# A change to a kernel

A Trainium2 kernel in raw Bass. Each change is traced through the code before it is run; then its result is given, and at the end why.

## The inputs

From the reference program:

~~~python
kernel_name = 'mk_adj_resnorm_d2_adj_r2_2f5a1f'
_drawn_inputs = setup_inputs
def setup_inputs(seed: int=0):
    np.random.seed(seed)
    _w = jnp.asarray
    def _rec_inputs():
        import jax
        import jax.numpy as jnp
        _gk = jax.random.key(seed)
        x = -9.806e-05 + 1 * jax.random.normal(jax.random.fold_in(_gk, 1), (4096, 64), jnp.float32)
        _a = jax.random.bernoulli(jax.random.fold_in(_gk, 2), 0.000488281, (4096, 4096))
        _a = jnp.logical_or(_a, jnp.swapaxes(_a, -1, -2))
        _a = jnp.logical_or(_a, jnp.eye(4096, dtype=bool))
        adj = _a.astype(jnp.int32)
        return (x, adj)
    x, adj = _rec_inputs()
    def _L0_gnn_setup():
        import jax, jax.numpy as jnp
        import numpy as np
        N = 4096
        D = 64
        NEG_INF = -9000000000000000.0
        LEAKY_SLOPE = 0.01
        key = jax.random.key(seed)
        k1, k2, k3 = jax.random.split(key, 3)
        h = jax.random.normal(k1, (N, D), dtype=jnp.float32)
        adj = jax.random.randint(k2, (N, N), 0, 2, dtype=jnp.int32)
        bound = float(np.sqrt(6.0 / (2 * D + 1)))
        a = jax.random.uniform(k3, (2 * D, 1), dtype=jnp.float32, minval=-bound, maxval=bound)
        return {'h': h, 'adj': adj, 'a': a}
    _L0_gnn_all = _L0_gnn_setup()
    _L0_gnn_in = {k: v for k, v in _L0_gnn_all.items() if k in ('a',)}
    del _L0_gnn_all
    def _L1_gnn_setup():
        import jax, jax.numpy as jnp
        import numpy as np
        ALPHA = 0.2
        NEG_INF = -9000000000000000.0
        key = jax.random.key(seed)
        k1, k2, k3, k4 = jax.random.split(key, 4)
        N, F_IN, F_OUT = (512, 64, 64)
        h = jax.random.normal(k1, (N, F_IN), dtype=jnp.float32)
        adj = jax.random.randint(k2, (N, N), 0, 2, dtype=jnp.int32)
        lim_W = 1.414 * np.sqrt(6.0 / (F_IN + F_OUT))
        W = jax.random.uniform(k3, (F_IN, F_OUT), minval=-lim_W, maxval=lim_W, dtype=jnp.float32)
        lim_a = 1.414 * np.sqrt(6.0 / (2 * F_OUT + 1))
        a = jax.random.uniform(k4, (2 * F_OUT, 1), minval=-lim_a, maxval=lim_a, dtype=jnp.float32)
        return {'h': h, 'adj': adj, 'W': W, 'a': a}
    _L1_gnn_all = _L1_gnn_setup()
    _L1_gnn_in = {k: v for k, v in _L1_gnn_all.items() if k in ('W', 'a')}
    del _L1_gnn_all
    return {'x': x, 'adj': adj, 'L0_gnn_a': _L0_gnn_in['a'], 'L1_gnn_W': _L1_gnn_in['W'], 'L1_gnn_a': _L1_gnn_in['a']}
def setup_inputs(seed=0):
    import zlib
    import numpy as np
    out = dict(_drawn_inputs(seed))
    spreads = {}
    factors = {}
    for name, (base, spread) in spreads.items():
        noise = np.random.default_rng([zlib.crc32(name.encode()), seed]).standard_normal(out[name].shape)
        drawn = base * np.exp(spread * noise) if base else spread * noise
        out[name] = jnp.asarray(drawn.astype(out[name].dtype))
    for name, factor in factors.items():
        out[name] = (out[name] * factor).astype(out[name].dtype)
    return out
~~~

## The kernel

This version passes the check below. Parts that the changes do not touch are left out, as marked.

~~~python
from contextlib import ExitStack
import concourse.bass as bass
from concourse import mybir
P = 128
N = 4096
F = 64
NQ = 8
TI = 4
KB = 8
NB = 4
ROWS = TI * P
KP = 2
NU = KB // KP
UW = KP * P
FD = F + 1
PD = F + 2
SPLIT = 3
WC = SPLIT * FD
SR = 8
MR = 4
SLOPE = (0.01, 0.2)
# ... lines 22 to 31 left out
LEAD = 2
LOOKS = (3, 5, 6)
LATE_LOOKS = (2, 4, 5, 6, 3)
# ... lines 35 to 41 stand in the diff
AX = mybir.AxisListType
F32 = mybir.dt.float32
BF16 = mybir.dt.bfloat16
# ... lines 45 to 51 left out
def fast_attention(nc, x, adj, a0, w1, a1, x1_dram, out, flag, stored):
    with ExitStack() as ctx:
        def sb(name, shape, dt):
            return ctx.enter_context(nc.sbuf_tensor(name, shape, dt))
        def ps(name, shape, dt):
            return ctx.enter_context(nc.psum_tensor(name, shape, dt))
        def sem(name):
            return ctx.enter_context(nc.semaphore(name))
        mask_t = sb("mask_t", [P, NQ, NU, TI * P], U32)
# ... lines 61 to 67 left out
        val = sb("val", [P, KB * NB, FD], F32)
        split = sb("split", [P, 2, NB, 2, 2, FD], F32)
        x_chunks = sb("x_chunks", [P, NQ * TI, F], F32)
# ... lines 71 to 74 left out
        ident = sb("ident", [P, P], F32)
        ones = sb("ones", [P, 1], F32)
        share = sb("share", [P, 1], F32)
        att1 = sb("att1", [F, 2], F32)
        proj = sb("proj", [P, 2, PD], F32)
# ... lines 80 to 85 stand in the diff
        acol = sb("acol", [P, 2, 2, NQ, TI], F32)
        stat = sb("stat", [P, 2], F32)
        gst = sb("gst", [2, 4], F32)
# ... lines 89 to 93 left out
        lone = sb("lone", [P, TI], F32)
        small = sb("small", [P, 6, TI], F32)
        bst = sb("bst", [P, TI, 6], F32)
# ... lines 97 to 103 stand in the diff
        wt = xout[0:F, :, :].rearrange("p t d -> p (t d)")[:, 0:P]
        acc = [ps(f"acc{t}", [P, 512], F32) for t in range(TI)]
        tb = ps("tb", [P, TI, P], F32)
        pg = ps("pg", [P, 512], F32)
        srcb = ps("srcb", [P, 2, 512], F32)
# ... lines 109 to 114 stand in the diff
        ones_set = sem("ones_set")
        ident_zero = sem("ident_zero")
        ident_set = sem("ident_set")
        ones_col = sem("ones_col")
        proj_zero = sem("proj_zero")
        wt_turned = sem("wt_turned")
        wt_copied = sem("wt_copied")
# ... lines 122 to 128 stand in the diff
        d_set = sem("d_set")
        looked = sem("looked")
        packed = sem("packed")
# ... lines 132 to 144 left out
        dcen_set = sem("dcen_set")
        b_set = sem("b_set")
# ... lines 147 to 179 left out
        out_end = sem("out_end")
        adj_v = adj.rearrange("(q p t) (u j) -> q u p t j", t=TI, p=P, u=NU)
# ... lines 182 to 188 stand in the diff
            return wmov[:, layer].rearrange("p (g b) c -> p g b c", b=NB)[:, i]
        def top_of(i):
            return parts_of(i).rearrange("p b s r c -> p (b s r c)").bitcast(BF16)\
                .rearrange("p (b s r c h) -> p b s r c h", b=NB, s=2, r=2, h=2)[:, :, :, :, :, 1]
# ... lines 193 to 195 left out
        mask_pairs = mask_t[:, :, :, :].rearrange("p q u i -> p (q u) i")
# ... lines 197 to 215 left out
        def is_first(q):
            return isinstance(q, int) and q == 0
        def is_second(q):
            return isinstance(q, int) and q == 1
# ... lines 220 to 240 left out
        def pair_ahead(layer, q, k):
            if layer == 1 or k % KP or is_last(q) and k == KB - KP or is_first(q) and k < KB - KP:
                return None
            return next_pair(q, k // KP)
        def mask_at(block):
# ... lines 246 to 257 stand in the diff
            return layer, q - 1, NQ * layer + q - 1
        def multiply(eng, ops, layer, i):
            n = NQ * layer + i
            g = i
            cs = slice(NB * g, NB * g + NB)
# ... lines 263 to 266 left out
            eng.wait_ge(b_set, b_lots(layer, g))
# ... lines 268 to 270 left out
            ops.tensor_tensor(parts_of(i)[:, :, :, 0, :], val[:, cs, :].unsqueeze(2).broadcast_to([P, NB, 2, FD]),
                              bcol[:, :, cs].rearrange("p s b -> p b s").unsqueeze(3).broadcast_to([P, NB, 2, FD]),
                              ALU.mult).then_inc(w_prod, 1)
        def epilogue_sums(eng, ops, layer, q, Q):
# ... lines 275 to 287 left out
            ops.tensor_tensor(num, num, tmp, ALU.add).then_inc(done, 1)
        def epilogue_empty_rows(eng, ops, layer, q, Q):
# ... lines 290 to 295 left out
            ops.tensor_tensor(den, num[:, :, F], zero_row, ALU.add).then_inc(done, 1)
            eng.wait_ge(mean_set, layer + 1)
            ops.tensor_tensor(tmpf, wide(zero_row, F), meanv[:, :].unsqueeze(1)
                                    .broadcast_to([P, TI, F]), ALU.mult).then_inc(done, 1)
            eng.wait_ge(done, base + 6)
            ops.tensor_tensor(numf, numf, tmpf, ALU.add).then_inc(done, 1)
        def epilogue_divide(eng, ops, layer, q, Q):
# ... lines 303 to 306 left out
            ops.tensor_tensor(numf, numf, wide(rden, F), ALU.mult).then_inc(done, 1)
            eng.wait_ge(done, base + 8)
            if layer == 1:
# ... lines 310 to 316 left out
                ops.tensor_scalar(tmpf, tmpf, -1.0, None, ALU.add).then_inc(done, 1)
                eng.wait_ge(done, base + 11)
                ops.tensor_tensor(numf, numf, tmpf, ALU.add).then_inc(done, 1)
                eng.wait_ge(done, base + 12)
            if layer == 0:
                ops.tensor_tensor(numf, numf, val[:, TI * q:TI * q + TI, 0:F], ALU.add).then_inc(done, 1)
            else:
                eng.wait_ge(res_landed, 16 * (q + 1))
                ops.tensor_tensor(numf, numf, resid[:, :, :], ALU.add).then_inc(done, 1)
        def epilogue_norm(eng, ops, layer, q, Q):
# ... lines 327 to 330 left out
            ops.tensor_scalar(var, mv[:, :, 1], EPS, None, ALU.add).then_inc(done, 1)
# ... lines 332 to 335 left out
        def epilogue_end(eng, ops, layer, q, Q):
# ... lines 337 to 345 left out
            ops.tensor_tensor(xout[:, :, :], numf, wide(rstd, F), ALU.mult).then_inc(done, 1)
        block = ctx.enter_context(nc.Block())
        @block.sync
# ... lines 349 to 354 stand in the diff
                sp.dma_start(att1[:, 1 - i:2 - i], a1[i * F:(i + 1) * F, :]).then_inc(w_landed, 16)
            def store(layer, q):
                sp.wait_ge(pdone[layer], EPI[layer] * (q + 1))
                sp.dma_start((x1_v if layer == 0 else out_v)[q], xout[:, :, :].rearrange("p t d -> p (t d)"))\
                    .then_inc(stored, 16)
            def load_resid(q):
                if later(q):
                    sp.wait_ge(pdone[1], EPI[1] * q - 4)
                sp.wait_ge(stored, 16 * NQ)
                sp.dma_start(resid[:, :, :].rearrange("p t d -> p (t d)"), x1_v[q]).then_inc(res_landed, 16)
# ... lines 365 to 369 left out
            all_supertiles(sp, body)
            sp.wait_ge(out_end, 1)
            sp.dma_start(out_v[NQ - 1], xout[:, :, :].rearrange("p t d -> p (t d)")).then_inc(stored, 16)
        @block.gpsimd
        def _(pool):
# ... lines 375 to 388 stand in the diff
                elif later(q):
                    pool.wait_ge(packed, pairs(q - 1, u))
# ... lines 391 to 418 stand in the diff
                done = before(layer, q)
                stages = {0: epilogue_sums, 1: epilogue_empty_rows, 2: epilogue_divide, 4: epilogue_norm,
                          5: epilogue_end}
                loads = {0: (0,), 3: (1,), 5: (2,), 6: (3,)} if layer == 0 and not (is_first(q) or is_last(q)) else {}
                groups = {}
                if layer == 0 and not (is_first(q) or is_second(q) or is_third(q)):
# ... lines 425 to 448 left out
            def add_values(g):
                pool.wait_ge(grp_set, 3 * g + 1)
                v = val[:, NB * g:NB * g + NB, 0:F]
                if g == 0:
                    nc.gpsimd.tensor_tensor(vsum[:, :, :], v[:, 0:2], v[:, 2:4], ALU.add).then_inc(val_summed, 1)
# ... lines 454 to 467 left out
            nc.gpsimd.tensor_tensor(lone_mean, wide(lone[:, :], F), meanv[:, :].unsqueeze(1).broadcast_to([P, TI, F]),
                                    ALU.mult).then_inc(lone_mean_set, 1)
            pool.wait_ge(var_end, 1)
            nc.gpsimd.tensor_tensor(rstd, var, mhalf, ALU.pow).then_inc(rstd_end, 1)
        @block.scalar
        def _(act):
# ... lines 474 to 499 stand in the diff
                if odd:
                    even_out(b, b_lots(1, g) - 1, g)
            def exps_of_s(layer, q0, q1):
                act.wait_ge(scen_set, s_lots(layer, q0))
                for side, scale in ((0, 1 - SLOPE[layer]), (1, SLOPE[layer] - 1)):
                    nc.scalar.activation(acol[:, layer, side, q0:q1, :].rearrange("p q t -> p (q t)"),
                                         scen[:, side, TI * q0:TI * q1], ACT.Exp, scale=scale).then_inc(a_set, 1)
            def keep_parts(layer, i):
                n = NQ * layer + i
                w = weights_of(layer, i).rearrange("p b (s c) -> p b s c", s=2)[:, :, :, 0:2 * FD]
                act.wait_ge(w_vec, WEIGH * n + 1)
                nc.scalar.copy(w, top_of(i).rearrange("p b s r c -> p b s (r c)")).then_inc(w_act, 1)
            def copy_turned(g):
# ... lines 513 to 516 left out
                nc.scalar.copy(xt[:, :, :], pg[:, 0:TI * F].rearrange("p (h i) -> p h i", i=P)).then_inc(xt_set, 1)
            def group_values(g):
# ... lines 519 to 521 left out
                vv = val[:, :, :].rearrange("p (g b) c -> p g b c", b=NB)
                dd = dcol[:, 1, :].rearrange("p (g b) -> p g b", b=NB)
                nc.scalar.copy(vv[:, g, :, 0:F], v[:, :, 0:F]).then_inc(grp_set, 1)
                nc.scalar.copy(dd[:, g, :], v[:, :, F]).then_inc(grp_set, 1)
                nc.scalar.copy(scol[:, 1, g, :], v[:, :, F + 1]).then_inc(grp_set, 1)
            def elu(q):
                act.wait_ge(pdone[1], EPI[1] * q + 9)
                nc.scalar.activation(tmp[:, :, 0:F], tmp[:, :, 0:F], ACT.Exp).then_inc(elu_exp, 1)
            def compare(layer, q, k):
                Q = NQ * layer + q
                u = KB * Q + k
# ... lines 533 to 539 stand in the diff
                for b in range(NB):
                    c = NB * k + b
                    ins = nc.scalar.activation(neg[:, k % SR, :, b], srcb[:, q % 2, :], ACT.Sign,
                                               bias=dcol[:, layer, c:c + 1])
                ins.then_inc(signs, 1)
            def body(layer, q):
                done = before(layer, q)
                for k in range(KB):
                    if layer == 1 and is_first(q) and k == KB - 1:
# ... lines 549 to 568 stand in the diff
                    if layer == 0 and is_last(q):
                        if k == 4:
                            exps_of_group(q - 2, 1)
                        if k == 5:
                            keep_parts(1, q - 3)
                    if layer == 1 and is_first(q):
# ... lines 575 to 597 left out
            nc.scalar.activation(tmp[:, :, 0:F], tmp[:, :, 0:F], ACT.Exp).then_inc(elu_exp, 1)
        @block.vector
        def _(dve):
            def look(n, made):
                dve.wait_ge(masked, made)
# ... lines 603 to 630 left out
            def find_max(layer, chunks):
                nc.vector.tensor_reduce(stat[:, 0:1], dcol[:, layer, 0:chunks], AX.X, ALU.max).then_inc(stat_set, 1)
            def spread_max(layer):
                dve.wait_ge(stat_turned, layer + 1)
                nc.vector.tensor_reduce(gst[0:1, 0:1], stat_bank(layer)[0:1, 0:P], AX.X, ALU.max).then_inc(gst_set, 1)
            def centre(layer, dst, src):
                dve.wait_ge(cmax_set, layer + 1)
                nc.vector.tensor_scalar(dst, src, cmax[:, layer, 0:1], ABOVE,
                                        ALU.subtract, ALU.min).then_inc(dcen_set, 1)
            def centre_group(g):
                centre(1, by_group(dcen)[:, g], by_group(dcol[:, 1, :])[:, g])
# ... lines 642 to 644 left out
            def clip_s(layer, q0, q1):
                flat, cs = scol[:, layer, q0:q1, :].rearrange("p q t -> p (q t)"), slice(TI * q0, TI * q1)
                nc.vector.tensor_scalar(scen[:, 0, cs], flat, cmax[:, layer, 0:1], 0.0, ALU.add, ALU.min)\
# ... lines 648 to 659 stand in the diff
                nc.vector.tensor_copy(scur[:, :], scol[:, layer, q, :]).then_inc(scur_set, 1)
            def weigh(layer, i):
                n = NQ * layer + i
# ... lines 663 to 671 left out
            def negative(layer, q, k):
# ... lines 673 to 675 left out
                if layer == 0:
                    dve.wait_ge(masked, k + 1 if is_first(q) else pieces(q, m))
# ... lines 678 to 689 left out
            def sum_parts(layer, q, Q, tiles=range(TI)):
# ... lines 691 to 694 left out
                for t in tiles:
# ... lines 696 to 699 left out
                    nc.vector.tensor_reduce(
                        part[:, t, :, :],
                        acc[t][:, 0:2 * WC].rearrange("p (s r c) -> p s c r", s=2, r=SPLIT),
                        AX.X, ALU.add).then_inc(acc_free, 1)
# ... lines 704 to 706 left out
            def take_stats(layer, q, Q):
# ... lines 708 to 710 left out
                dve.wait_ge(bn_part, TI * (Q + 1))
                apart(dve, q)
# ... lines 713 to 719 stand in the diff
                dve.wait_ge(looked, NU * NQ + 1)
                nc.vector.tensor_reduce(strange[:, :], odd[:, :], AX.X, ALU.max).then_inc(limits, 1)
# ... lines 722 to 726 left out
                nc.vector.tensor_reduce(ok[:, 0:1], lim[:, :, :].rearrange("p a b -> p (a b)"), AX.X, ALU.min)\
# ... lines 728 to 730 left out
            def set_flag():
                dve.wait_ge(ok_turned, 1)
                nc.vector.tensor_reduce(ok[0:1, 1:2], pg[0:1, P:2 * P], AX.X, ALU.min).then_inc(ok_set, 1)
                dve.wait_ge(ok_set, 3)
                nc.vector.tensor_scalar(flag[0:1, 0:1], ok[0:1, 1:2], 0.5, None, ALU.is_lt).then_inc(flag_set, 1)
            def take_mean(layer):
                dve.wait_ge(mean_ps, layer + 1)
                shares = pg[:, :] if layer == 0 else pg[:, 0:2 * F]
                nc.vector.tensor_reduce(meanv[:, :], shares.rearrange("p (c f) -> p f c", f=F), AX.X, ALU.add)\
                    .then_inc(mean_set, 1)
            def times(c0, c1, which, out):
# ... lines 742 to 773 stand in the diff
                done = before(1, 0)
                for k in range(KB):
# ... lines 776 to 802 left out
            def body(layer, q):
# ... lines 804 to 808 left out
                for k in range(KB):
# ... lines 810 to 818 left out
                    if layer == 0 and is_first(q) and k < KB - 1:
                        extract_single(k + 1)
                    if pair_ahead(layer, q, k):
                        pack(*pair_ahead(layer, q, k))
                    elif k and pair_ahead(layer, q, k - 1):
# ... lines 824 to 829 stand in the diff
                        if k == 2:
                            take_reciprocal(*done[0:2])
                        if k == 3:
                            take_stats(*done)
                    if layer == 0 and is_third(q) and k in LOOKS:
                        look(LOOKS.index(k), pieces(1, NU - 1))
                    if layer == 1 and not is_first(q):
                        if is_second(q) and k in sorted(LATE_LOOKS[:FEWER]):
                            look(len(LOOKS) + sorted(LATE_LOOKS[:FEWER]).index(k), pieces(NQ - 1, NU - 1))
                        if not (is_second(q) or is_last(q)) and k in LATE_LOOKS:
                            look(5 * q - 10 + len(LOOKS) + FEWER + sorted(LATE_LOOKS).index(k), pieces(NQ - 1, NU - 1))
# ... lines 841 to 844 left out
                    if layer == 1 and is_second(q) and k == 1:
                        take_mean(1)
# ... lines 847 to 870 stand in the diff
                        elif layer == 0:
                            set_scur(NQ, 1, 0)
                    if layer == 0 and is_third(q):
                        if k == 1:
                            dve.wait_ge(grp_set, 3 * CENTRES)
                            find_max(1, NB * CENTRES)
# ... lines 877 to 889 left out
            def finish():
# ... lines 891 to 894 left out
                def sum_tile(t):
# ... lines 896 to 899 left out
                    nc.vector.tensor_reduce(
                        part[:, t, :, :],
                        acc[t][:, 0:2 * WC].rearrange("p (s r c) -> p s c r", s=2, r=SPLIT),
                        AX.X, ALU.add).then_inc(tile_summed, 1)
                def add_sides(t):
                    dve.wait_ge(side_scaled, t + 1)
                    nc.vector.scalar_tensor_tensor(num[:, t, :], part[:, t, 1, :], acol[:, 1, 1, q, t:t + 1],
                                                   num[:, t, :], ALU.mult, ALU.add).then_inc(tile_added, 1)
# ... lines 908 to 916 left out
                nc.vector.tensor_tensor(den, num[:, :, F], lone[:, :], ALU.add).then_inc(rows_end, 1)
                dve.wait_ge(lone_mean_set, 1)
                nc.vector.tensor_tensor(numf, numf, lone_mean, ALU.add).then_inc(rows_end, 1)
# ... lines 920 to 923 left out
                nc.vector.tensor_tensor(numf, numf, wide(rden, F), ALU.mult).then_inc(rows_end, 1)
# ... lines 925 to 927 left out
                nc.vector.scalar_tensor_tensor(numf, numf, 0.0, resid[:, :, :], ALU.max, ALU.add).then_inc(rows_end, 1)
                dve.wait_ge(rows_end, 4)
                dve.wait_ge(elu_exp, NQ)
                nc.vector.scalar_tensor_tensor(numf, tmpf, -1.0, numf, ALU.add, ALU.add).then_inc(rows_end, 1)
                dve.wait_ge(rows_end, 5)
                for t in range(TI):
                    ins = nc.vector.bn_stats(bst[:, t, :], num[:, t, 0:F])
                ins.then_inc(rows_end, 1)
                dve.wait_ge(rows_end, 6)
                for t in range(TI):
                    ins = nc.vector.bn_aggr(mv[:, t, :], bst[:, t, :])
                ins.then_inc(rows_end, 1)
                dve.wait_ge(rows_end, 7)
                nc.vector.tensor_scalar(var, mv[:, :, 1], EPS, None, ALU.add).then_inc(var_end, 1)
# ... lines 942 to 945 left out
                nc.vector.tensor_tensor(xout[:, :, :], numf, wide(rstd, F), ALU.mult).then_inc(out_end, 1)
# ... lines 947 to 949 left out
        def _(pe):
            def turn_words(words, piece):
                if later(piece):
                    pe.wait_ge(masked, piece)
                for t in range(TI):
                    ins = nc.tensor.transpose(tb[:, t, :], words[:, t, :], ident[:, :])
                ins.then_inc(turned, 1)
            def turn_single(k):
                pe.wait_ge(adj_landed[k // KP][k % KP], 16)
# ... lines 959 to 962 left out
            def spread_rows(Q, bank):
# ... lines 964 to 968 left out
                for t in range(TI):
                    ins = nc.tensor.transpose(srcb[:, bank, t * P:(t + 1) * P], scur[:, t:t + 1].broadcast_to([P, P]),
                                              ident[:, :])
                ins.then_inc(spread, 1)
            def turn_stat(layer):
                pe.wait_ge(stat_set, layer + 1)
                nc.tensor.transpose(stat_bank(layer)[0:1, 0:P], stat[:, 0:1], ident[:, :]).then_inc(stat_turned, 1)
            def spread_stat(layer):
                pe.wait_ge(gst_set, layer + 1)
                nc.tensor.matmul(stat_bank(layer)[:, P:P + 1], ones[0:1, 0:1].broadcast_to([1, P]), gst[0:1, 0:1], start=True, stop=True)\
                    .then_inc(max_spread, 1)
            def turn_group(g):
# ... lines 981 to 985 left out
                if is_second(g):
                    pe.wait_ge(cmax_set, 2)
                apart(pe, g)
                for h in range(TI // 2):
                    ins = nc.tensor.transpose(pg[:, h * P:(h + 1) * P],
# ... lines 991 to 996 stand in the diff
                                           proj[:, :, :].rearrange("p t c -> p (t c)"), start=True, stop=True)
                ins.then_inc(projected, 1)
            def products(layer, q, k, between):
# ... lines 1000 to 1003 left out
                if is_first(q):
# ... lines 1005 to 1009 left out
                for t in range(TI):
# ... lines 1011 to 1015 left out
                    for b in range(NB):
                        c = NB * k + b
                        for side, m in enumerate((pos8[:, k % MR], neg8[:, k % SR])):
                            first = k == 0 and b == 0 and side == 0
                            last = k == KB - 1 and b == NB - 1 and side == 1
                            ins = nc.tensor.matmul(
                                acc[t][:, side * WC:(side + 1) * WC], m[:, t * P:(t + 1) * P, b],
                                wmov[:, layer, c, side * WC:(side + 1) * WC], start=first, stop=last, skip_group_check=True)
                    if k == KB - 1 and t < TI - 1:
                        ins.then_inc(acc_ready, 1)
                ins.then_inc(mm_done, 1)
            def one_tile(t, k):
                for b in range(NB):
                    c = NB * k + b
                    for side, m in enumerate((pos8[:, k % MR], neg8[:, k % SR])):
                        last = k == KB - 1 and b == NB - 1 and side == 1
                        ins = nc.tensor.matmul(
# ... lines 1033 to 1035 left out
            def last_two_steps():
# ... lines 1037 to 1042 left out
                    one_tile(t, KB - 1).then_inc(acc_ready, 1)
                one_tile(2, KB - 2)
                one_tile(2, KB - 1).then_inc(acc_ready, 1)
# ... lines 1046 to 1070 stand in the diff
                done = before(layer, q)
                for k in range(KB):
                    def between():
                        if layer == 0 and is_first(q) and k + LEAD < KB:
                            turn_single(k + LEAD)
# ... lines 1076 to 1082 stand in the diff
                                             start=True, stop=True).then_inc(mean_ps, 1)
                        if layer == 0 and is_third(q) and k == 2:
                            spread_stat(1)
# ... lines 1086 to 1090 left out
                        if layer == 1 and is_first(q) and k == 4:
# ... lines 1092 to 1097 left out
                    if layer == 1 and is_last(q) and k == 6:
                        pe.wait_ge(ok_set, 2)
                        nc.tensor.transpose(pg[0:1, P:2 * P], ok[:, 0:1], ident[:, :]).then_inc(ok_turned, 1)
# ... lines 1101 to 1111 left out
def general_attention(nc, x, adj, a0, w1, a1, out):
# ... lines 1113 to 1116 left out
    with ExitStack() as ctx:
        def sb(name, shape, dt):
            return ctx.enter_context(nc.sbuf_tensor(name, shape, dt))
        def sem(name):
            return ctx.enter_context(nc.semaphore(name))
# ... lines 1122 to 1125 left out
        ident = sb("g_ident", [P, P], F32)
# ... lines 1127 to 1147 left out
        spread_ps = ctx.enter_context(nc.psum_tensor("g_spread_ps", [P, TI, P], F32))
        turn_ps = ctx.enter_context(nc.psum_tensor("g_turn_ps", [P, 2, TI, P], F32))
        sum_ps = ctx.enter_context(nc.psum_tensor("g_sum_ps", [P, F], F32))
# ... lines 1151 to 1184 left out
        def _(sp):
            sp.dma_start(xg[:, 0], x.rearrange("(t p) d -> p t d", p=P)).then_inc(landed, 16)
# ... lines 1187 to 1189 left out
            sp.dma_start(wg[:, :], w1).then_inc(landed, 16)
            for layer in range(2):
                def row_tile(r):
                    n = R * layer + r
                    if not isinstance(n, int) or n > 0:
                        sp.wait_ge(tile_done, n)
                    sp.dma_start(adj_t[:, :], adj.rearrange("(t p) j -> t p j", p=P)[r]).then_inc(adj_landed, 16)
                    if layer == 1:
                        sp.wait_ge(tile_done, n + 1)
                        sp.dma_start(out.rearrange("(t p) d -> t p d", p=P)[r], o[:, :]).then_inc(stored, 16)
# ... lines 1200 to 1202 left out
            sp.wait_ge(stored, 16 * R)
        @block.gpsimd
        def _(pool):
            nc.gpsimd.memset(ident[:, :], 0.0).then_inc(ident_zero, 1)
# ... lines 1207 to 1215 left out
        def _(act):
            for layer in range(2):
                with act.Fori(0, R) as r:
# ... lines 1219 to 1221 left out
                    nc.scalar.activation(e[:, :], e[:, :], ACT.Exp, bias=nmax[:, :]).then_inc(exps, 1)
                    if layer == 1:
                        act.wait_ge(rows_done[1], ROW_STEPS[1] * r + 2)
                        nc.scalar.activation(low[:, :], low[:, :], ACT.Exp).then_inc(low_exp, 1)
        @block.tensor
        def _(pe):
            pe.wait_ge(constants, 2)
            pe.wait_ge(landed, 16 * 4)
            for layer in range(2):
                if layer == 1:
                    with pe.Fori(0, R) as c:
                        pe.wait_ge(chunk_copied, c + 1)
                        pe.nop(nofuse=True)
                        nc.tensor.transpose(xct_ps[:, :], xc[:, :], ident[:, :]).then_inc(chunk_turned, 1)
# ... lines 1236 to 1240 left out
                for g in range(G):
                    if layer or g:
                        pe.wait_ge(d_row_set, G * layer + g)
                    for t in range(TI):
                        c = TI * g + t
                        ins = nc.tensor.matmul(spread_ps[:, t, :], d_col[:, c:c + 1].broadcast_to([P, P]), ident[:, :],
                                               start=True, stop=True)
                    ins.then_inc(d_spread, 1)
                with pe.Fori(0, R) as r:
# ... lines 1250 to 1252 left out
                    def turn(g):
# ... lines 1254 to 1256 left out
                        for t in range(TI):
                            c = TI * g + t
                            ins = nc.tensor.transpose(turn_ps[:, g % 2, t, :], e[:, c * P:(c + 1) * P], ident[:, :])
                        ins.then_inc(w_turned, 1)
                    turn(0)
                    for g in range(G):
# ... lines 1263 to 1266 left out
                        for t in range(TI):
                            c = TI * g + t
                            ins = nc.tensor.matmul(sum_ps[:, :], pt[:, g % 2, t, :], values(layer)[:, c, :],
# ... lines 1270 to 1394 left out
~~~

## The check

Each version is built for the chip and then run in the instruction-level simulator with its race detector on. The run must end, and the outputs must be finite and agree with the reference within bounds. A version can fail by a data race, a semaphore race, a deadlock, NaN or inf, wrong values, a read of memory that it has not written, or a refusal by the build. The simulator fills memory that was never written with NaN and refuses most reads of bytes that still belong to an earlier tile.

## Change 1, to the kernel above

~~~diff
--- before.py
+++ after.py
@@ -35,7 +35,9 @@
 FEWER = 4
 WEIGH = 2
 XP = 4
-MEAN_STEPS = (2, 4)
+MEAN_STEPS = (4, 5, 6, 7)
+LOTS = ((0, 1), (1, 2), (2, 4))
+AT_W, AT_A, AT_D = 0, 128, 256
 SUMS = 0
 ALU = mybir.AluOpType
 ACT = mybir.ActivationFunctionType
@@ -80,6 +82,7 @@
         dcol = sb("dcol", [P, 2, KB * NB], F32)
         scol = sb("scol", [P, 2, NQ, TI], F32)
         scur = sb("scur", [P, TI], F32)
+        ablk = sb("ablk", [P, 4], F32)
         dcen = sb("dcen", [P, KB * NB], F32)
         scen = sb("scen", [P, 2, NQ * TI], F32)
         bcol = sb("bcol", [P, 2, KB * NB], F32)
@@ -97,7 +100,8 @@
         mv = sb("mv", [P, TI, 2], F32)
         def spare(q):
             return mask_t[:, q, :, :].rearrange("p u i -> p (u i)").bitcast(F32).rearrange("p (t d) -> p t d", d=F)
-        s_prod, d_prod = spare(NQ - 1), spare(NQ - 2)
+        s_prod, d_prod = spare(NQ - 1)[:, 0:2 * TI], spare(NQ - 1)[:, 2 * TI:4 * TI]
+        xt_all = mask_t[:, NQ - 2, :, :].rearrange("p u i -> p (u i)").bitcast(F32).rearrange("p (n i) -> p n i", i=P)
         spare_rows = resid[:, :, :].rearrange("p t d -> p (t d)")
         att0 = spare_rows[:, 0:2 * F].rearrange("p (s d) -> p s d", s=2)
         wl1 = spare_rows[:, 2 * F:3 * F]
@@ -109,6 +113,13 @@
         x_landed = [sem(f"x_landed{i}") for i in range(XP)]
         val_set = sem("val_set")
         a_landed = sem("a_landed")
+        ablk_zero = sem("ablk_zero")
+        ablk_landed = sem("ablk_landed")
+        share_set = sem("share_set")
+        x_turned = sem("x_turned")
+        xt_act = sem("xt_act")
+        xt_dve = sem("xt_dve")
+        sd_made = sem("sd_made")
         w_landed = sem("w_landed")
         adj_landed = [[sem(f"adj_landed{i}_{h}") for h in range(KP)] for i in range(NU)]
         res_landed = sem("res_landed")
@@ -122,7 +133,6 @@
         wa_ready = sem("wa_ready")
         proj_set = sem("proj_set")
         s_first = sem("s_first")
-        s_next = sem("s_next")
         d_mult = sem("d_mult")
         s_set = sem("s_set")
         proj_low = sem("proj_low")
@@ -182,7 +192,7 @@
         x_v = x.rearrange("(h q p t) d -> h p q (t d)", h=XP, t=TI, p=P)
         x1_v = x1_dram.rearrange("(q p t) d -> q p (t d)", t=TI, p=P)
         out_v = out.rearrange("(q p t) d -> q p (t d)", t=TI, p=P)
-        half, piece = NQ * TI // 2, NQ * TI // XP
+        piece = NQ * TI // XP
         def parts_of(i):
             return split[:, is_odd(i)]
         def weights_of(layer, i):
@@ -246,12 +256,14 @@
             return block // KP, block % KP
         def is_weak(g):
             return mask_at(g)[1] == 1
+        def lot_of(g):
+            return [NB * g < piece * h1 for h0, h1 in LOTS].index(True)
         def b_lots(layer, g):
             if layer == 0:
-                return 3 if is_weak(g) else 2
-            return 3 + 2 * (g + 1)
+                return 3 * lot_of(g) + (3 if is_weak(g) else 2)
+            return 3 * len(LOTS) + 2 * (g + 1)
         def s_lots(layer, q):
-            return 6 if layer else 2 if q < 2 else 4
+            return 4 if layer else 2
         def before(layer, q):
             if is_first(q):
                 return None if layer == 0 else (0, NQ - 1, NQ - 1)
@@ -349,6 +361,10 @@
         def _(sp):
             sp.dma_start(att0[:, :, :], a0.rearrange("(s d) o -> o s d", s=2).partition_broadcast(P)
                          .rearrange("p o s d -> p (o s) d")).then_inc(a_landed, 16)
+            sp.wait_ge(ablk_zero, 1)
+            for i in range(2):
+                sp.dma_start(ablk[i * F:(i + 1) * F, :].rearrange("p (s j) -> p s j", j=2)[:, :, i],
+                             a0.rearrange("(s d) o -> d (s o)", s=2)).then_inc(ablk_landed, 16)
             for i in range(2):
                 sp.dma_start(wl1[i * F:(i + 1) * F, :], w1).then_inc(w_landed, 16)
             for i in range(2):
@@ -375,14 +391,14 @@
             nc.gpsimd.memset(ident[:, :], 0.0).then_inc(ident_zero, 1)
             nc.gpsimd.memset(odd[:, :], 0).then_inc(looked, 1)
             nc.gpsimd.memset(ones[:, :], 1.0).then_inc(ones_set, 1)
-            nc.gpsimd.memset(share[:, :], 1.0 / N).then_inc(ones_set, 1)
+            nc.gpsimd.memset(ablk[:, :], 0.0).then_inc(ablk_zero, 1)
             nc.gpsimd.memset(mhalf, -0.5).then_inc(ones_set, 1)
             pool.wait_ge(ident_zero, 1)
             nc.gpsimd.affine_select(out=ident[:, :], in_=ident[:, :], compare_op=ALU.not_equal, fill=1.0,
                                     base=0, pattern=[[-1, P]], channel_multiplier=1).then_inc(ident_set, 1)
             nc.gpsimd.memset(val[:, :, F:FD], 1.0).then_inc(ones_col, 1)
             nc.gpsimd.memset(proj[:, :, :], 0.0).then_inc(proj_zero, 1)
-            pool.wait_ge(ones_set, 3)
+            pool.wait_ge(ones_set, 2)
             def load_adj(q, u):
                 if is_second(q):
                     pool.wait_ge(turned, KP * (u + 1))
@@ -391,28 +407,24 @@
                 for h in range(KP):
                     cs = slice(h * P * NB, (h + 1) * P * NB)
                     nc.gpsimd.dma_start(enc8[h][:, u, :, cs], adj_v[q, u][:, :, cs]).then_inc(adj_landed[u][h], 16)
-            pool.wait_ge(x_landed[0], 16)
+            pool.wait_ge(a_landed, 16)
             load_adj(0, 0)
             pool.wait_ge(x_landed[2], 16)
             load_adj(0, 1)
-            pool.wait_ge(w_landed, 16 * 4)
-            pool.wait_ge(proj_zero, 1)
-            for i in range(2):
-                nc.gpsimd.tensor_copy(proj[i * F:(i + 1) * F, i, 0:F], wl1[i * F:(i + 1) * F, :]).then_inc(proj_low, 1)
-                pool.wait_ge(proj_low, i + 1)
-            pool.wait_ge(a_landed, 16)
-            pool.wait_ge(x_landed[1], 16)
-            pool.wait_ge(d_mult, XP)
-            nc.gpsimd.tensor_tensor(s_prod[:, TI:half], x_chunks[:, TI:half],
-                                    att0[:, 0, :].unsqueeze(1).broadcast_to([P, half - TI, F]), ALU.mult)\
-                .then_inc(s_next, 1)
             load_adj(0, 2)
-            pool.wait_ge(val_set, 2)
             pool.wait_ge(ones_col, 1)
             for i in range(KB):
+                if NB * i % piece == 0:
+                    pool.wait_ge(val_set, NB * i // piece + 1)
                 multiply(pool, nc.gpsimd, 0, i)
                 if i == 0:
                     load_adj(0, NU - 1)
+                    pool.wait_ge(w_landed, 16 * 4)
+                    pool.wait_ge(proj_zero, 1)
+                    for j in range(2):
+                        nc.gpsimd.tensor_copy(proj[j * F:(j + 1) * F, j, 0:F], wl1[j * F:(j + 1) * F, :])\
+                            .then_inc(proj_low, 1)
+                        pool.wait_ge(proj_low, j + 1)
                 if i % KP == 1:
                     load_adj(1, i // KP)
             def body(layer, q):
@@ -474,26 +486,29 @@
             for h in range(XP):
                 act.dma_start(x_chunks[:, h * piece:(h + 1) * piece].rearrange("p (k b) d -> p k (b d)", b=NB), x_v[h])\
                     .then_inc(x_landed[h], 16)
-            act.wait_ge(x_landed[0], 16)
-            act.wait_ge(x_landed[1], 16)
-            nc.scalar.copy(val[:, 0:half, 0:F], x_chunks[:, 0:half]).then_inc(val_set, 1)
-            act.wait_ge(x_landed[2], 16)
-            act.wait_ge(x_landed[3], 16)
-            nc.scalar.copy(val[:, half:, 0:F], x_chunks[:, half:]).then_inc(val_set, 1)
-            act.wait_ge(wt_turned, 1)
-            nc.scalar.copy(wt[:, :], tb[0:F, 0, :]).then_inc(wt_copied, 1)
-            def exps_of_d(layer, c0, c1, n):
+            act.wait_ge(ones_set, 1)
+            nc.scalar.activation(share[:, :], ones[:, :], ACT.Copy, scale=1.0 / N).then_inc(share_set, 1)
+            for h in range(XP):
+                cs = slice(h * piece, (h + 1) * piece)
+                act.wait_ge(x_landed[h], 16)
+                nc.scalar.copy(val[:, cs, 0:F], x_chunks[:, cs]).then_inc(val_set, 1)
+            for h in range(1, XP - 1):
+                act.wait_ge(x_turned, h)
+                nc.scalar.copy(xt_all[:, TI * (h - 1):TI * h, :], acc[h][:, :].rearrange("p (n i) -> p n i", i=P))\
+                    .then_inc(xt_act, 1)
+            def exps_of_lot(n):
+                c0, c1 = (piece * h for h in LOTS[n])
                 act.wait_ge(dcen_set, n + 1)
                 nc.scalar.activation(bcol[:, 0, c0:c1], dcen[:, c0:c1], ACT.Exp).then_inc(b_set, 1)
-                nc.scalar.activation(bcol[:, 1, c0:c1], dcen[:, c0:c1], ACT.Exp, scale=SLOPE[layer])\
-                    .then_inc(b_set, 1)
+                nc.scalar.activation(bcol[:, 1, c0:c1], dcen[:, c0:c1], ACT.Exp, scale=SLOPE[0]).then_inc(b_set, 1)
+                even_out(bcol[:, :, c0:c1].rearrange("p s (g b) -> p s g b", b=NB)[:, :, 1::2, :], 3 * n + 2)
             def even_out(weak, sets, g=0):
                 act.wait_ge(b_set, sets)
                 apart(act, g)
                 nc.scalar.activation(weak, weak, ACT.Copy, scale=WEAKER).then_inc(b_set, 1)
             def exps_of_group(g, odd):
                 d, b = by_group(dcen), bcol[:, :, :].rearrange("p s (g b) -> p s g b", b=NB)[:, :, g]
-                act.wait_ge(dcen_set, g + 2)
+                act.wait_ge(dcen_set, g + 1 + len(LOTS))
                 apart(act, g)
                 nc.scalar.activation(b[:, 0], d[:, g], ACT.Exp)
                 nc.scalar.activation(b[:, 1], d[:, g], ACT.Exp, scale=SLOPE[1]).then_inc(b_set, 2 - odd)
@@ -533,7 +548,7 @@
                 if k == 0:
                     act.wait_ge(spread, Q + 1)
                 if layer == 0 and is_first(q):
-                    act.wait_ge(d_set, k // KP + 1)
+                    act.wait_ge(d_set, lot_of(k) + 1)
                 if later(u - SR + 1):
                     act.wait_ge(mm_done, u - SR + 1)
                 apart(act, q)
@@ -549,20 +564,18 @@
                         copy_turned(NQ - 1)
                         group_values(NQ - 1)
                         exps_of_group(NQ - 1, 1)
+                    if layer == 0 and is_first(q) and k == 0:
+                        exps_of_lot(0)
                     compare(layer, q, k)
                     if layer == 0 and is_first(q):
-                        if k == 0:
-                            exps_of_d(0, 0, KB * NB, 0)
-                        else:
-                            if k == 1:
-                                even_out(bcol[:, :, :].rearrange("p s (g b) -> p s g b", b=NB)[:, :, 1::2, :], 2)
-                            keep_parts(0, k - 1)
+                        if k in (1, 3):
+                            exps_of_lot(k // KP + 1)
+                        keep_parts(0, k)
+                        if k == 2:
+                            act.wait_ge(wt_turned, 1)
+                            nc.scalar.copy(wt[:, :], pg[0:F, AT_W:AT_W + P]).then_inc(wt_copied, 1)
                         if k == 6:
-                            exps_of_s(0, 0, 2)
-                    if layer == 0 and is_second(q) and k == 0:
-                        keep_parts(0, KB - 1)
-                    if layer == 0 and is_second(q) and k == KB - 1:
-                        exps_of_s(0, 2, NQ)
+                            exps_of_s(0, 0, NQ)
                     if layer == 0 and not (is_first(q) or is_second(q) or is_last(q)):
                         if k == 6:
                             exps_of_group(q - 2, is_odd(q))
@@ -648,12 +661,23 @@
                     .then_inc(scen_set, 1)
                 nc.vector.tensor_scalar(scen[:, 1, cs], flat, cmax[:, layer, 0:1], 0.0, ALU.add, ALU.max)\
                     .then_inc(scen_set, 1)
-            def sum_s(q0, q1, sums):
-                dve.wait_ge(s_next, 1)
-                dve.wait_ge(s_first, 2 if q1 == NQ else 1)
-                nc.vector.tensor_reduce(scol[:, 0, q0:q1, :].rearrange("p q t -> p (q t)"), s_prod[:, TI * q0:TI * q1],
-                                        AX.X, ALU.add).then_inc(s_set, 1)
-                dve.wait_ge(s_set, sums)
+            def sum_s(q):
+                cs = slice(TI * q, TI * q + TI)
+                times(TI * q, TI * q + TI, 0, s_prod).then_inc(s_first, 1)
+                dve.wait_ge(s_first, q + 1)
+                nc.vector.tensor_reduce(scol[:, 0, q, :], s_prod[:, cs], AX.X, ALU.add).then_inc(s_set, 1)
+            def take_pieces(n):
+                h0, h1 = LOTS[n]
+                c0, c1 = piece * h0, piece * h1
+                made = pg[:, AT_D + 2 * (c0 - piece):AT_D + 2 * (c1 - piece)].rearrange("p (n s j) -> p s n j", s=2, j=2)
+                dve.wait_ge(sd_made, h1 - 1)
+                for col, s, done in ((dcol[:, 0, c0:c1], 1, d_set),
+                                     (scol[:, 0].rearrange("p q t -> p (q t)")[:, c0:c1], 0, s_set)):
+                    nc.vector.tensor_copy(col.rearrange("p (n j) -> p n j", j=2), made[:, s]).then_inc(done, 1)
+            def centre_lot(n):
+                c0, c1 = (piece * h for h in LOTS[n])
+                dve.wait_ge(d_set, n + 1)
+                centre(0, dcen[:, c0:c1], dcol[:, 0, c0:c1])
             def set_scur(Q, layer, q):
                 if later(Q):
                     dve.wait_ge(spread, Q)
@@ -713,7 +737,7 @@
                 for t in range(TI):
                     nc.vector.bn_aggr(mv[:, t, :], bst[:, t, :]).then_inc(bn_done, 1)
             def find_limits(layer):
-                dve.wait_ge(dcen_set, NQ + 1 if layer else 1)
+                dve.wait_ge(dcen_set, len(LOTS) + NQ * layer)
                 for i, op in enumerate((ALU.min, ALU.max)):
                     nc.vector.tensor_reduce(lim[:, i, layer:layer + 1], dcen[:, :], AX.X, op).then_inc(limits, 1)
             def judge():
@@ -742,32 +766,22 @@
                 return nc.vector.tensor_tensor(out[:, c0:c1], x_chunks[:, c0:c1], over_rows(att0[:, which, :], c1 - c0),
                                                ALU.mult)
             dve.wait_ge(a_landed, 16)
-            def sum_d(h):
-                dve.wait_ge(d_mult, h + 1)
-                cs = slice(h * piece, (h + 1) * piece)
-                nc.vector.tensor_reduce(dcol[:, 0, cs], d_prod[:, cs], AX.X, ALU.add).then_inc(d_set, 1)
             dve.wait_ge(x_landed[0], 16)
             times(0, piece, 1, d_prod).then_inc(d_mult, 1)
-            times(0, TI, 0, s_prod).then_inc(s_first, 1)
-            sum_d(0)
-            dve.wait_ge(s_first, 1)
-            nc.vector.tensor_reduce(scol[:, 0, 0, :], s_prod[:, 0:TI], AX.X, ALU.add).then_inc(s_set, 1)
+            dve.wait_ge(d_mult, 1)
+            nc.vector.tensor_reduce(dcol[:, 0, 0:piece], d_prod[:, :], AX.X, ALU.add).then_inc(d_set, 1)
+            dve.wait_ge(d_set, 1)
+            find_max(0, piece)
+            sum_s(0)
             dve.wait_ge(s_set, 1)
             set_scur(0, 0, 0)
-            for h in range(1, XP):
-                dve.wait_ge(x_landed[h], 16)
-                times(h * piece, (h + 1) * piece, 1, d_prod).then_inc(d_mult, 1)
-                sum_d(h)
-            dve.wait_ge(d_set, XP)
-            find_max(0, KB * NB)
-            dve.wait_ge(proj_zero, 1)
-            dve.wait_ge(wa_ready, 1)
-            for i in range(2):
-                nc.vector.tensor_copy(proj[i * F:(i + 1) * F, i, F:PD], tb[i * F:(i + 1) * F, 1, 0:2])\
-                    .then_inc(proj_set, 1)
             spread_max(0)
+            sum_s(1)
             take_max(0)
-            centre(0, dcen[:, :], dcol[:, 0, :])
+            centre_lot(0)
+            dve.wait_ge(x_turned, XP - 1)
+            nc.vector.tensor_copy(xt_all[:, TI * (XP - 2):TI * (XP - 1), :],
+                                  acc[XP - 1][:, :].rearrange("p (n i) -> p n i", i=P)).then_inc(xt_dve, 1)
             extract_single(0)
             weigh(0, 0)
             def change_layers():
@@ -824,6 +838,9 @@
                         extract(*pair_ahead(layer, q, k - 1))
                     if done is not None and k == SUMS:
                         sum_parts(*done, range(TI // 2, TI))
+                    if layer == 0 and is_first(q) and k < len(LOTS) - 1:
+                        take_pieces(k + 1)
+                        centre_lot(k + 1)
                     if layer == 0 and is_first(q) and k < KB - 1:
                         weigh(0, k + 1)
                     if done is not None and done[0] == 0:
@@ -847,24 +864,20 @@
                     if layer == 1 and is_second(q) and k == 3:
                         find_limits(1)
                     if layer == 0 and is_first(q):
-                        if k == 1:
-                            sum_s(1, 2, 2)
                         if k == 4:
-                            clip_s(0, 0, 2)
+                            dve.wait_ge(s_set, 4)
+                            clip_s(0, 0, NQ)
+                        if k == 3:
+                            dve.wait_ge(proj_zero, 1)
+                            dve.wait_ge(wa_ready, 1)
+                            for i in range(2):
+                                nc.vector.tensor_copy(proj[i * F:(i + 1) * F, i, F:PD],
+                                                      pg[i * F:(i + 1) * F, AT_A:AT_A + 2]).then_inc(proj_set, 1)
                     if layer == 0 and is_second(q):
                         if k == 1:
                             take_mean(0)
-                        if k == 2:
-                            sum_s(2, 4, 3)
                         if k == 3:
-                            dve.wait_ge(val_set, 2)
                             find_limits(0)
-                        if k == 4:
-                            times(half, NQ * TI, 0, s_prod).then_inc(s_first, 1)
-                        if k == 5:
-                            sum_s(4, NQ, 4)
-                        if k == 6:
-                            clip_s(0, 2, NQ)
                     if k == 2:
                         if not is_last(q):
                             set_scur(Q + 1, layer, q + 1)
@@ -991,6 +1004,8 @@
                                               xout[:, 2 * h:2 * h + 2, :].rearrange("p t d -> p (t d)"), ident[:, :])
                 ins.then_inc(rows_turned, 1)
             def project_group(g):
+                if is_first(g):
+                    pe.wait_ge(proj_low, 2)
                 pe.wait_ge(xt_set, g + 1)
                 for h in range(TI // 2):
                     ins = nc.tensor.matmul(pg[:, 2 * h * PD:2 * (h + 1) * PD], xt[:, h, :],
@@ -1046,25 +1061,42 @@
                 one_tile(3, KB - 2).then_inc(mm_done, 1)
                 one_tile(3, KB - 1).then_inc(mm_done, 1)
             def mean_pass(h):
-                pe.wait_ge(x_landed[h], 16)
+                if h == 0:
+                    pe.wait_ge(share_set, 1)
+                    pe.wait_ge(proj_set, 2)
+                    pe.wait_ge(s_set, 4)
+                    pe.wait_ge(x_landed[0], 16)
                 ins = nc.tensor.matmul(pg[:, :], share[:, :].broadcast_to([P, P]), x_chunks[:, h * piece:(h + 1) * piece],
                                        start=h == 0, stop=h == XP - 1)
                 if h == XP - 1:
                     ins.then_inc(mean_ps, 1)
-            pe.wait_ge(ones_set, 3)
-            mean_pass(0)
+            def turn_piece(h):
+                pe.wait_ge(x_landed[h], 16)
+                for n in range(TI):
+                    c = h * piece + 2 * n
+                    ins = nc.tensor.transpose(acc[h][:, n * P:(n + 1) * P],
+                                              x_chunks[:, c:c + 2, :].rearrange("p t d -> p (t d)"), ident[:, :])
+                ins.then_inc(x_turned, 1)
+            def project_piece(h):
+                if h < XP - 1:
+                    pe.wait_ge(xt_act, h)
+                else:
+                    pe.wait_ge(xt_dve, 1)
+                for n in range(TI * (h - 1), TI * h):
+                    ins = nc.tensor.matmul(pg[:, AT_D + 4 * n:AT_D + 4 * n + 4], xt_all[:, n, :], ablk[:, :],
+                                           start=True, stop=True)
+                ins.then_inc(sd_made, 1)
+            pe.wait_ge(ones_set, 2)
             pe.wait_ge(ident_set, 1)
-            pe.wait_ge(w_landed, 16 * 4)
-            nc.tensor.transpose(tb[0:F, 0, :], wl1[:, :], ident[:, :]).then_inc(wt_turned, 1)
+            turn_piece(1)
+            turn_stat(0)
+            turn_piece(2)
+            spread_stat(0)
             spread_rows(0, 0)
-            pe.wait_ge(wt_copied, 1)
-            nc.tensor.matmul(tb[:, 1, 0:2], wt[:, :], att1[:, :], start=True, stop=True).then_inc(wa_ready, 1)
-            turn_stat(0)
-            spread_stat(0)
-            pe.wait_ge(proj_set, 2)
-            pe.wait_ge(proj_low, 2)
+            turn_piece(3)
             turn_single(0)
-            mean_pass(1)
+            pe.wait_ge(ablk_landed, 16 * 2)
+            project_piece(1)
             turn_single(1)
             def body(layer, q):
                 Q = NQ * layer + q
@@ -1076,7 +1108,16 @@
                         elif pair_ahead(layer, q, k):
                             turn_pair(*pair_ahead(layer, q, k))
                         if layer == 0 and is_first(q) and k in MEAN_STEPS:
-                            mean_pass(XP - len(MEAN_STEPS) + MEAN_STEPS.index(k))
+                            mean_pass(MEAN_STEPS.index(k))
+                        if layer == 0 and is_first(q) and k == 0:
+                            project_piece(2)
+                            project_piece(3)
+                            pe.wait_ge(w_landed, 16 * 4)
+                            nc.tensor.transpose(pg[0:F, AT_W:AT_W + P], wl1[:, :], ident[:, :]).then_inc(wt_turned, 1)
+                        if layer == 0 and is_first(q) and k == 2:
+                            pe.wait_ge(wt_copied, 1)
+                            nc.tensor.matmul(pg[:, AT_A:AT_A + 2], wt[:, :], att1[:, :], start=True, stop=True)\
+                                .then_inc(wa_ready, 1)
                         if layer == 1 and is_second(q) and k == 0:
                             pe.wait_ge(val_summed, 2 * NQ - 1)
                             nc.tensor.matmul(pg[:, 0:2 * F], share[:, :].broadcast_to([P, P]), vsum[:, :, :],
~~~

### Trace

1. The diff, in order.
 - Constants: `MEAN_STEPS` becomes four steps and `LOTS` is new; `AT_W, AT_A, AT_D = 0, 128, 256` are offsets in `pg`.
 - SBUF: `ablk` [P,4]; `s_prod`, `d_prod` share `spare(7)`; `xt_all` lies in mask slot 6.
 - Semaphores: seven new names, `s_next` gone.
 - Counts: `b_lots`, `s_lots`, `lot_of`.
 - SP: two `ablk` loads.
 - Pool: `share` memset replaced by `ablk`; `proj` copies and `val_set` waits moved.
 - ACT: `share`, four `val` copies, two `xt_all` copies from `acc[1..2]`, `exps_of_lot`, `keep_parts(0, k)`, the `wt` copy from `pg`.
 - DVE: `sum_s`, `take_pieces` from `pg`, `centre_lot`, the `proj` copy from `pg`.
 - PE: `turn_piece` into `acc[1..3]`, `project_piece` into `pg`, `wt`/`wa` into `pg`, all mean passes later.

2. Indices. `piece` = 32/4 = 8. `turn_piece(1)` takes chunk pairs 8-9 to 14-15. `project_piece(1)` runs n = 0..3 into columns 256..271, piece 2 into 272..287, piece 3 into 288..303. `take_pieces(1)` reads 256 + 2*(8-8) to 272; `take_pieces(2)` reads 272..304. Blocks are (n s j). The `ablk` DMA puts a0's half s in column 2s+i on partitions 64i onward, so s=1 goes to `dcol` and s=0 to `scol`. The values match.

3. Storage before first read. `ablk` is zeroed, `ablk_zero` waited, both loads waited by `ablk_landed, 16 * 2`. `xt_all` uses 12 of slot 6's 16 blocks of 128. `d_prod[:, 0:8]` is spare rows 8..15 and `s_prod` rows 0..7, so they are disjoint. `share` is written by ACT after `ones_set` 1 (the `ones` memset comes first on Pool) and read after `share_set`. These close.

4. Counts. Each lot gives `b_set` three increments; g=0 waits 2, g=1 waits 3, g=2 waits 5, g=4 waits 8, g=7 waits 9. Layer 1 adds two per group from 9: g=0 waits 11. `dcen_set` reaches 3, then group g needs g+4, and `find_limits(1)` needs 11. `scen_set` is 2 and then 4. `ones_set` now totals 2 and printed waits ask 1 or 2. `s_set` goes 1, 2, 3, 4. The waits on `a_set` are not printed, nor are any `ones_set` waits in left-out lines.

5. Is there a cycle? PE needs `xt_act` 1 for `project_piece(1)`; ACT makes it after `x_turned` 1, which precedes it on PE. DVE's `xt_dve` copy needs `x_turned` 3, from `turn_piece(3)`, which comes after `spread_rows(0, 0)`; that needs only earlier DVE work. At k=0 DVE waits `sd_made` 1, made in the preamble; at k=1 it waits 3, made in PE's k=0 `between`. ACT's lot 1 at k=1 needs `dcen_set` 2, made by DVE at k=0; lot 2 at k=3 needs DVE at k=1. `wt_turned` is made at k=0, the copy at ACT k=2, `wa` at PE k=2, `proj` at DVE k=3. The mean at k=4 waits `proj_set` 2 and `s_set` 4, both made by then. No cycle shows.

6. `acc` reuse. Products at k=0 write `acc[1..3]`. `project_piece(1)` waits for ACT's read of `acc[1]`. The other two waits stand in `between`, whose position in `products` is left out. The weights for k=0 come from `keep_parts(0, 0)`, after both ACT copies, and from `weigh(0, 0)`, after the DVE copy. The left-out waits on those weights would close it; ScalarE and VectorE are strict FIFO by the Trainium skill's PSUM page.

7. `scol[:, 0, 1, :]` is read by `set_scur(1, 0, 1)` at k=2. Its `s_set` 2 is not waited for directly, but `centre_lot(1)` waits `d_set` 2, from a later DVE instruction on that FIFO, so the value is old by then.

8. The mean group. `mean_pass(0)` with `start=True` covers all 512 columns of `pg`; pieces 1 to 3 follow at k=5, 6, 7. `take_pieces` is over by `s_set` 4, the `proj` read by `proj_set` 2, and the `wt` read before `wa`. No other matmul into `pg` opens between k=4 and k=7, so the sums stay whole.

9. Question: who else touches `pg` during DVE's reads? `pg` is [P,512] F32, exactly one 2 KiB bank. At DVE k=0, `take_pieces(1)` waits `dve.wait_ge(sd_made, h1 - 1)`, that is 1, then copies columns 256..271 on 128 partitions, twice. On PE at k=0, `turn_single(2)` comes first; its `turn_words` waits `masked`, made by DVE's extraction. Then `project_piece(2)` waits only `xt_act` 2, and `project_piece(3)` only `xt_dve` 1. Both were raised before `take_pieces(1)` starts. Each issues four matmuls into columns 272..303 of the same bank, on all quadrants.

10. Does anything hold PE back until those copies end? The copies raise `d_set` 2 and `s_set` 3. PE's first `s_set` wait is for 4, in `mean_pass(0)` at k=4. `masked` 2 comes from `extract_single(1)`, which DVE issues just before `take_pieces(1)`. The same event thus lets both engines go: PE turns four blocks and starts writing `pg` while DVE reads it. No printed line orders the pair.

11. A second such pair: `take_pieces(2)` starts on `sd_made` 3, and right after that increment PE waits only `w_landed` and transposes `wl1` into `pg[0:F, 0:128]`, quadrants 0 and 1 of the same bank. Addresses are disjoint, the bank is not. By the Trainium skill's PSUM page a TensorE write and a VectorE read of one bank and quadrant at once raise a collision even on disjoint columns, and ordering must go by bank.

12. Remaining: `wa` into `pg` at k=2 follows the ACT copy by `wt_copied`, but nothing in PE waits for `take_pieces(2)` at DVE k=1 there except the weights needed for k=2. That leans on `weigh(0, 2)`, which DVE issues later, so it is probably ordered.

13. Forecast. Values, counts and waits agree, and no deadlock appears. The likely first failure is the unordered PE write against the DVE read in `pg`'s bank at k=0. The columns differ, so a detector that goes by address alone would let it run through to right values. That is the main doubt.

Verdict before the run: it fails with a data race (chance of passing: 45 in 100).

### Result

The version was refused by the build.

~~~text
ValueError: Your last dimension for ablk ap.ap=[[4, 64], [2, 2]] isn't contiguous! This results in O(n) DMAs for 1 element each. Fix or silence with `dma_start(..., allow_slow_non_contiguous=True)` or `with nc.allow_non_contiguous_dma(reason=...)`, which add [1, 1] padding
  line 1433, in kernel: program(nc, *args)
  line 1414, in program: fast_attention(nc, x, adj, a0, w1, a1, x1_dram, out, flag, stored)
  line 360, in fast_attention: @block.sync
  line 366, in _: sp.dma_start(ablk[i * F:(i + 1) * F, :].rearrange("p (s j) -> p s j", j=2)[:, :, i],
~~~

## Trying a fix

The build refuses the added load into `ablk`. The message's `ap=[[4, 64], [2, 2]]` belongs to `ablk`: rows of 4 elements, 64 partitions, then 2 elements taken 2 apart. The view `"p (s j) -> p s j", j=2` indexed with `i` selects columns `i` and `i + 2`, so the last dimension has step 2 and every element is its own descriptor. The source `"(s d) o -> d (s o)"` also steps 64 elements between its two values, so reordering `ablk`'s columns alone would not cure it. Unless the kernel explicitly allows the slow form, each transfer must end in a contiguous dimension. Splitting it by `s` gives [64, 1] columns on both sides, the form of the passing `att1` loads, and keeps the layout `take_pieces` reads. Four loads then increment `ablk_landed`, so PE must wait for `16 * 4`.

~~~diff
--- before.py
+++ after.py
@@ -364,6 +364,7 @@
             sp.wait_ge(ablk_zero, 1)
             for i in range(2):
-                sp.dma_start(ablk[i * F:(i + 1) * F, :].rearrange("p (s j) -> p s j", j=2)[:, :, i],
-                             a0.rearrange("(s d) o -> d (s o)", s=2)).then_inc(ablk_landed, 16)
+                for s in range(2):
+                    sp.dma_start(ablk[i * F:(i + 1) * F, 2 * s + i:2 * s + i + 1],
+                                 a0[s * F:(s + 1) * F, :]).then_inc(ablk_landed, 16)
             for i in range(2):
                 sp.dma_start(wl1[i * F:(i + 1) * F, :], w1).then_inc(w_landed, 16)
@@ -1096,5 +1097,5 @@
             turn_piece(3)
             turn_single(0)
-            pe.wait_ge(ablk_landed, 16 * 2)
+            pe.wait_ge(ablk_landed, 16 * 4)
             project_piece(1)
             turn_single(1)
~~~

The four columns are the same cells with the same values as before, and each load now has the shape of the `att1` loads, so the refusal should go. The one printed wait counts all four. The build stopped early in SP's block, so later faults may still show: the left-out waits around `between`, and the `pg` bank, where PE writes beside DVE's reads in `take_pieces`. Their columns are disjoint, so a check by address would pass them. The risk stays considerable. Chance of passing: 60 in 100.

The patched version failed with a data race.

~~~text
PsumBankConflict: PSUM bank conflict (core 0): PE WRITE(pg) and the earlier DVE READ(pg) both use PSUM bank 5, partitions 0-31, and nothing orders them: the earlier instruction is DVE instruction #20 and engine PE is only synchronized with DVE instructions through #18. Two engines may not access one 2048-byte PSUM bank within the same 32-partition quadrant at the same time, reads included and whether or not their bytes overlap (here partitions 0-127 on DVE and 0-127 on PE): the bank is one single-ported RAM per partition and the hardware does not arbitrate. On trn2 the NEFF runs to completion and NRT reports TRAINIUM_NC_ERROR_TYPE_PSUM_COLLISION (NRT_EXEC_COMPLETED_WITH_ERR, code 1004), a colliding read can return corrupted data and a colliding Activation or DVE write is mostly dropped; measured for every pairing of a PE write, an Activation read or write and a DVE read or write in one block, clean across quadrants and across banks. Order the two with a semaphore wait, or put them on different banks. (neuron-cc's scheduler fences such pairs, in a pass concourse does not run; Tile ser
~~~

### A second try, on top of the first

The refusal of the `ablk` load is gone; a fault it hid now shows. PE writes `pg`, bank 5, while DVE instruction #20 reads it; PE is synchronised only through #18. Likely #18 is `extract_single(1)`, whose `masked` releases `turn_single(2)`. `take_pieces(1)` follows on DVE with two reads, and `project_piece(2)` waits only `xt_act`, so nothing orders its writes after them. The change brought both. `s_set` 3 marks the second read's end, so PE must wait for it before `project_piece(2)`. The `wl1` transpose repeats the slip against `take_pieces(2)`, and the `wt` copy reads that bank too. Moving the transpose to k=1, behind `s_set` 4, orders both through `wt_turned`. Ordering likely suits better than another bank, since `acc`, `tb`, `pg` and `srcb` already take all eight. The message is cut at its end.

~~~diff
--- before.py
+++ after.py
@@ -1112,6 +1112,9 @@
                             mean_pass(MEAN_STEPS.index(k))
                         if layer == 0 and is_first(q) and k == 0:
+                            pe.wait_ge(s_set, 3)
                             project_piece(2)
                             project_piece(3)
+                        if layer == 0 and is_first(q) and k == 1:
+                            pe.wait_ge(s_set, 4)
                             pe.wait_ge(w_landed, 16 * 4)
                             nc.tensor.transpose(pg[0:F, AT_W:AT_W + P], wl1[:, :], ident[:, :]).then_inc(wt_turned, 1)
~~~

DVE raises `s_set` 3 after needing only `sd_made` 1 from the preamble, and `s_set` 4 after `sd_made` 3 from PE's k=0, so the printed waits close no cycle. ACT takes `wt_turned` at k=2, after PE's k=1, and the `wa` product stays at k=2. Later `pg` writes already wait for `wt_copied`, `proj_set` and `s_set` 4. The risk left is in the left-out waits of `weigh` and `products`, or another bank pair not yet reached, such as in `acc`. Chance of passing: 77 in 100.

The patched version passed the check.

The run confirms both waits together; the moved `wl1` transpose was not tested alone, and the patched version was not run on a chip. The patch cures both faults, giving up the overlap of `project_piece(2)` with DVE's reads and the transpose at k=0. "needing only `sd_made` 1" holds for `take_pieces(1)` alone: `extract_single(1)` stands before it on DVE. That #18 is `extract_single(1)` was a guess at left-out lines.

## Why change 1 failed

Two rules decide. In raw Bass the build refuses a `dma_start` whose last dimension is not contiguous unless the kernel explicitly allows it; the Trainium skill's page "DMA: Bandwidth & Descriptors" gives the reason, one descriptor per element. The kernel before the change had no `ablk`, and its `att1` loads take one column each. The four new loads still move 256 single elements (4 of 64, where there were 2 of 128), so the form is cured and the element count is not.

The second rule is step 11's: order between two engines in PSUM goes by bank and quadrant, not by address. Before the change DVE summed its products from SBUF, and the `wl1` transpose and the `wa` product went to `tb`, so `take_pieces` and its reads of `pg` did not exist. The patched version holds PE by `s_set`, which `take_pieces` raises only with its second read.

On a chip. The build refuses this version, so no program exists and nothing reaches a chip.

The trace in hindsight. The refusal was missed, since no step checked the form of the new load. Step 3 closed `ablk` on order alone, and what it says of the order is true: "`ablk` is zeroed, `ablk_zero` waited, both loads waited". Step 2 had followed the same load for its values only. Neither wrote out the steps of `[:, :, i]`, so the load's legality was assumed.

Steps 9 and 10 had found the second fault, which the second run then reported. Step 13's forecast of it as the first failure was wrong, because the build stopped earlier, and its doubt about a detector that goes by address alone is answered: the check goes by bank.

Step 11's pair got no run of its own. In the patched version `pe.wait_ge(s_set, 4)` stands before the transpose at k=1. It also orders the `wa` matmul, which step 12 had left at "probably ordered", and through `wt_turned` the `wt` copy. Both were probably ordered before the patch as well: ahead of the copy at k=2, ACT's `keep_parts(0, 2)` waits for `w_vec` 5, which `weigh(0, 2)` seems to raise after `take_pieces(2)` on DVE, though the lines of `weigh` are left out. Step 12 missed this route when it named the weights as the only one; the pair that needed the new wait is the transpose against `take_pieces(2)`.

To carry over. For a new DMA with a rearranged or indexed view on either side, write out the step and count of each remaining dimension. Check that the last one is contiguous, or that the kernel explicitly allows the slow form. For each PSUM bank that two engines use, check that a wait orders every pair of accesses in one quadrant, even where their columns differ.
